# A change to a kernel

A Trainium2 kernel in raw Bass. Each change is traced through the code before it is run; then its result is given, and at the end why.

## The inputs

From the reference program:

~~~python
kernel_name = 'mk_adaln_ffn_d1_seqx_r4_2dda2a'
~~~

The reference program's inputs, by name, type and shape:

~~~text
x: float32 [32, 64, 1024]
itok_B_0_7: int32 [32]
L0_cond_W: float32 [1024, 1024]
L0_cond_Wr: float32 [8, 1024]
L0_cond_A: float32 [8, 16, 1024]
L0_cond_B: float32 [8, 1024, 16]
L0_ffn_lora_A: float32 [8, 16, 1024]
L0_ffn_lora_B: float32 [8, 1024, 16]
L0_ffn_W: float32 [1024, 1024]
L0_ffn_bias: float32 [1024]
L0_ffn_lora_weights: float32 [8]
~~~

## The kernel

This version passes the check below. Parts that the changes do not touch are left out, as marked.

~~~python
import concourse.bass as bass
from concourse import mybir
from contextlib import ExitStack
ROWS, D = 2048, 1024
P = 128
KD = D // P
KH = KD // 2
E, R = 8, 16
ER = E * R
HALF = 512
NH = D // HALF
SEQ = 64
HR = ER + E
SUBS = 2
PAIRS = ROWS // (SUBS * P)
LANG_BIAS = 5.0
SCALING = 2.0
BELOW = -3.0e38
RAW = 4
WARM_UP = 11
KB = 1024
PIECES = [("F00", 0), ("W0", 1), ("F01", 2), ("F02", 3), ("F03", 0), ("W1", 1), ("W2", 2),
          ("F10", 3), ("F11", 0), ("F12", 1), ("F13", 2),
          ("W3", 0), ("W4", 1), ("W5", 0), ("W6", 1), ("W7", 0), ("W8", 1)]
W_ROWS = [0, 4, 1, 5, 2, 6, 3, 8, 7]
W_SLOT = [0, 1, 2, 0, 1, 0, 1, 0, 1]
FT_BANK = [4, 5, 6, 7, 1, 2, 3, 4, 5, 6, 7, 1, 4, 5, 6, 7]
BLOCKS = [(0, 0), (1, 0), (2, 0), (0, 1), (1, 1), (2, 1), (3, 0), (3, 1), (4, 0), (4, 1), (5, 0), (5, 1),
          (6, 0), (6, 1), (7, 0), (8, 0), (8, 1), (7, 1)]
M_BANK = [0, 2, 1, 3, 4, 5] + [n % 6 for n in range(6, len(BLOCKS))]
B11, B21, B22, BF = "B11", "B21", "B22", "BF"
B12 = "B12"
def what_block(n):
    j, h = BLOCKS[n]
    d = W_ROWS[j]
    if d == KD:
        return BF, h
    return (((B11, B12), (B21, B22))[d // KH][h], d % KH)
ACT_READS = {B11: ("hi", "raw"), B21: ("hi", "raw"), B12: ("raw",), B22: ("hi",), BF: ("hi",)}
DVE_READS = {B11: ("lo",), B21: ("lo",), B12: ("t1",), B22: ("lo", "t3"), BF: ("lo",)}
ACT_AFTER, DVE_AFTER = {}, {}
# ... lines 42 to 46 left out
def act_reads_to(n):
    return ACT_AFTER[what_block(n), ACT_READS[what_block(n)[0]][-1]]
def dve_reads_to(n):
    return DVE_AFTER[what_block(n), DVE_READS[what_block(n)[0]][-1]]
T_ORDER = ("T1", "T3", "T2", "T4")
def t_done(name, p):
    return len(T_ORDER) * p + T_ORDER.index(name) + 1
A_KINDS = ("A11", "A12", "A21", "A22")
SPLIT_KINDS = ("A11", "A12", "A22")
S_KINDS = ("S1", "S2", "S3", "S4")
PRODUCTS = ("P1", "P2", "P3", "P4", "P5", "P6", "P7")
LEFT = {"P1": "A11", "P2": "A12", "P3": "S4", "P4": "A22", "P5": "S1", "P6": "S2", "P7": "S3"}
RIGHT = {"P1": B11, "P2": B21, "P3": B22, "P4": "T4", "P5": "T1", "P6": "T2", "P7": "T3"}
def adaln_ffn(nc, xt, xn, ids, w_blocks, wr, a, lora_a, lora_b, ffn_w, bias, lora_weights, out):
    f32, f32r, i32 = mybir.dt.float32, mybir.dt.float32r, mybir.dt.int32
    ALU = mybir.AluOpType
    ACT = mybir.ActivationFunctionType
    AX = mybir.AxisListType
    slot_of, loaded = {}, {}
    fills = [0] * RAW
    for name, slot in PIECES:
        fills[slot] += 1
        slot_of[name], loaded[name] = slot, 16 * fills[slot]
    ctx = ExitStack()
    with ctx:
        def sb(name, shape, dt=f32):
            return ctx.enter_context(nc.sbuf_tensor(name, shape, dt))
        def sem(name):
            return ctx.enter_context(nc.semaphore(name))
        ident = sb("ident", [P, P])
# ... lines 77 to 98 left out
        arena = sb("arena", [P, 201 * KB // 4])
        def at(name, kb, shape, dt=f32):
            return nc.alloc_sbuf_tensor_at(name, shape, dt, offset=base + int(kb * KB))
        T_AT = [12, 40, 68, 96]
        D_AT = [0, 28, 56, 84]
        direct = [at(f"direct{p}", D_AT[p], [P, 2, 3, HALF], f32r) for p in range(KH)]
        diff = [at(f"diff{p}", T_AT[p], [P, 2, 4, HALF], f32r) for p in range(KH)]
        f_hi = [at(f"f{h}_hi", 96 + 32 * h, [P, KD, HALF], f32r) for h in range(NH)]
        f_lo = [at(f"f{h}_lo", 112 + 32 * h, [P, KD, HALF], f32r) for h in range(NH)]
# ... lines 108 to 116 left out
        X_AT = {"A22b": 160, "S2": 164, "A11": 168, "A12": 172, "A22a": 180,
                "S1": 144, "S3": 148, "S4": 152}
        x_op = {k: at(f"x_{k}", kb, [P, 2, KH, P], f32r) for k, kb in X_AT.items()}
        raw = [at(f"raw{s}", 184 + 4 * s, [P, 1024]) for s in range(RAW)]
        x_raw = {k: at(f"raw_{k}", 184 + 2 * i, [P, HALF]) for i, k in enumerate(A_KINDS)}
        bf = at("bf", 192, [P, NH, 2, HALF], f32r)
        m_raw = [at(f"m_raw{p}", kb, [P, 4, HALF]) for p, kb in enumerate((68, 76, 176))]
        m_raw.append(m_raw[2])
        M_SLOT = {"T2": 0, B11: 0, "T4": 1, B21: 1, "T3": 2, B12: 2, "T1": 3}
        lora = at("lora", 56, [P, 4, HALF])
        af_hi, af_lo = at("af_hi", 40, [P, D], f32r), at("af_lo", 44, [P, D], f32r)
        bf_hi, bf_lo = at("bf_hi", 48, [P, D], f32r), at("bf_lo", 52, [P, D], f32r)
        AF_STAGE, BF_STAGE = [0, 2], [1, 3]
        halves = [slice(h * HALF, (h + 1) * HALF) for h in range(NH)]
        s_raw = {k: at(f"raw_{k}", kb, [P, HALF]) for k, kb in (("S1", 176), ("S2", 178), ("S3", 124.5), ("S4", 116.5))}
        def op_of(kind, q):
            return x_op[f"A22{'ab'[q % 2]}" if kind == "A22" else kind]
        ps = ctx.enter_context(nc.psum_tensor("ps", [P, 8, 512], f32))
        H_BANK, T_BANK = [6, 7], 7
        A_BANK, B_BANK, C_BANK = 0, 1, 2
        raw_loaded = [sem(f"raw_loaded{s}") for s in range(RAW)]
# ... lines 138 to 140 left out
        ids_loaded, bias_loaded = sem("ids_loaded"), sem("bias_loaded")
        x_loaded = {k: sem(f"x_loaded_{k}") for k in A_KINDS}
        nat_loaded = [sem(f"nat_loaded{b}") for b in range(2)]
        stored = [sem(f"stored{b}") for b in range(2)]
        af_hi_done, af_lo_done = sem("af_hi_done"), sem("af_lo_done")
        bf_hi_done, bf_lo_done = sem("bf_hi_done"), sem("bf_lo_done")
        ft_product, ft_added, ft_hi_done = sem("ft_product"), sem("ft_added"), sem("ft_hi_done")
        ft0_even_lo, ft0_odd_lo, ft1_lo = sem("ft0_even_lo"), sem("ft0_odd_lo"), sem("ft1_lo")
        w_hi_done, w_lo_done, w_front_lo = sem("w_hi_done"), sem("w_lo_done"), sem("w_front_lo")
        m_product, m_act_read, m_dve_read = sem("m_product"), sem("m_act_read"), sem("m_dve_read")
        t2_raw, t4_raw = sem("t2_raw"), sem("t4_raw")
        t_hi_done, t_lo_done = sem("t_hi_done"), sem("t_lo_done")
        ident_zero, ident_ready = sem("ident_zero"), sem("ident_ready")
        rank_ready, ids_ready, lang_hit, lang_ready = (sem(n) for n in ("rank_ready", "ids_ready", "lang_hit",
                                                                        "lang_ready"))
        x_hi_done = {k: sem(f"x_hi_{k}") for k in SPLIT_KINDS + S_KINDS}
        x_lo_done = {k: sem(f"x_lo_{k}") for k in SPLIT_KINDS + S_KINDS}
        s_summed = {k: sem(f"summed_{k}") for k in S_KINDS}
        product_done = {k: sem(f"done_{k}") for k in PRODUCTS}
        rank11, rank21, rank22, rank12 = (sem(f"rank{n}") for n in (11, 21, 22, 12))
# ... lines 161 to 177 left out
        def _(sp):
            dram = {f"W{n}": w_blocks[d] for n, d in enumerate(W_ROWS)}
            dram |= {f"F{h}{q}": ffn_w[h, q] for h in range(NH) for q in range(KD // 2)}
            def load_low_rank(h):
                sp.dma_start(lora[:, AF_STAGE[h], :], lora_a[:, halves[h]]).then_inc(af_loaded[h], 16)
                sp.dma_start(lora[:, BF_STAGE[h], :], lora_b[:, halves[h]]).then_inc(bf_loaded[h], 16)
                if h == 0:
                    sp.dma_start(coef[:, :], lora_weights.rearrange("(e a) -> e a", a=1)
                                 .unsqueeze(1).to_broadcast([E, R, 1])).then_inc(coef_loaded, 16)
            ended = {"F03": [(ft0_even_lo, 1), (ft0_odd_lo, 1)], "W1": [(w_lo_done, 1), (w_front_lo, 1)],
                     "W2": [(ft0_even_lo, 2), (ft0_odd_lo, 2)], "F10": [(ft0_even_lo, 3), (ft0_odd_lo, 3)],
                     "F11": [(ft0_even_lo, 4), (ft0_odd_lo, 4)], "F12": [(w_lo_done, 2), (w_front_lo, 2)],
                     "F13": [(w_lo_done, 3)], "W3": [(ft1_lo, 4)], "W4": [(ft1_lo, 6)],
                     "W5": [(w_lo_done, 4)], "W6": [(w_lo_done, 5)], "W7": [(w_lo_done, 6)], "W8": [(w_lo_done, 7)]}
            load_low_rank(0)
            for name, slot in PIECES:
                for s, count in ended.get(name, []):
                    sp.wait_ge(s, count)
                sp.dma_start(raw[slot][:, :], dram[name]).then_inc(raw_loaded[slot], 16)
                if name == "F00":
                    load_low_rank(1)
# ... lines 199 to 202 left out
            def load_x(kind, q):
                sp.dma_start(x_raw[kind][:, :], xt[4 * q + A_KINDS.index(kind)]).then_inc(x_loaded[kind], 16)
            def load_nat(q):
                for s in range(SUBS):
                    sp.dma_start(x_nat[:, q % 2, s, :], xn[SUBS * q + s]).then_inc(nat_loaded[q % 2], 16)
            def store(q, n, made):
                s, h = n // 10 - 1, n % 10 - 1
                sp.wait_ge(c_done[n], made)
                sp.dma_start(out[SUBS * q + s, :, halves[h]], x_nat[:, q % 2, s, halves[h]]).then_inc(stored[q % 2], 16)
            sp.wait_ge(w_lo_done, 8)
            load_x("A11", 0)
            load_x("A12", 0)
            sp.wait_ge(w_lo_done, 9)
            load_x("A21", 0)
            load_x("A22", 0)
# ... lines 218 to 251 left out
            for b in range(2):
                sp.wait_ge(stored[b], 64 * PAIRS // 2)
        @block.scalar
        def _(act):
            def hi_af(h):
                act.wait_ge(af_loaded[h], 16)
                nc.scalar.activation(af_hi[:, halves[h]], lora[:, AF_STAGE[h], :], ACT.Copy).then_inc(af_hi_done, 1)
            def hi_bf(h):
                act.wait_ge(coef_loaded, 16)
                act.wait_ge(bf_loaded[h], 16)
                nc.scalar.activation(bf_hi[:, halves[h]], lora[:, BF_STAGE[h], :], ACT.Copy, scale=coef[:, 0:1])\
                  .then_inc(bf_hi_done, 1)
            def hi_ft(h, *chunks):
                for c in chunks:
                    act.wait_ge(ft_added, KD * h + c + 1)
                    nc.scalar.activation(f_hi[h][:, c, :], raw[slot_of[f"F{h}{c // 2}"]][:, halves[c % 2]],
                                         ACT.Copy).then_inc(ft_hi_done, 1)
            def hi_w(n):
                slot = slot_of[f"W{n}"]
                act.wait_ge(raw_loaded[slot], loaded[f"W{n}"])
                if n >= 3:
                    act.wait_ge(m_product, {3: 4, 4: 5, 5: 8, 6: 10, 7: 12, 8: 14}[n])
                nc.scalar.activation(w_hi[W_SLOT[n]][:, :, :].rearrange("p c n -> p (c n)"), raw[slot][:, :],
                                     ACT.Copy).then_inc(w_hi_done, 1)
            def read_block(n):
                kind, p = what_block(n)
                src = ps[:, M_BANK[n], :]
                act.wait_ge(m_product, n + 1)
                for what in ACT_READS[kind]:
                    if what == "raw":
                        if p == 3:
                            act.wait_ge(t_lo_done, t_done({B11: "T2", B21: "T4", B12: "T3"}[kind], 2))
                        dst = m_raw[p][:, M_SLOT[kind], :]
                    elif kind == BF:
                        dst = bf[:, p, 0, :]
                    else:
                        dst = direct[p][:, 0, (B11, B21, B22).index(kind), :]
                    nc.scalar.activation(dst, src, ACT.Copy).then_inc(m_act_read, 1)
            def hi_t(p, *names):
                for name in names:
                    if p == 2:
                        act.wait_ge(t_lo_done, t_done("T4", 1))
                    if p == 3:
                        act.wait_ge(m_product, 16)
                    if name in ("T1", "T3"):
                        act.wait_ge(m_dve_read, DVE_AFTER[(B12, p), "t1"] if name == "T1" else DVE_AFTER[(B22, p), "t3"])
                    else:
                        act.wait_ge(t2_raw if name == "T2" else t4_raw, p + 1)
                    nc.scalar.activation(diff[p][:, 0, T_ORDER.index(name), :], m_raw[p][:, M_SLOT[name], :],
                                         ACT.Copy).then_inc(t_hi_done, 1)
            def hi_x(kind, q):
                if kind in A_KINDS:
                    act.wait_ge(x_loaded[kind], 16 * (q + 1))
                else:
                    act.wait_ge(s_summed[kind], q + 1)
                user = next(k for k in PRODUCTS if LEFT[k] == kind)
                back = 2 if kind == "A22" else 1
                if q >= back:
                    act.wait_ge(product_done[user], q - back + 1)
                nc.scalar.activation(op_of(kind, q)[:, 0, :, :].rearrange("p c n -> p (c n)"),
                                     (x_raw | s_raw)[kind][:, :], ACT.Copy).then_inc(x_hi_done[kind], 1)
            def set_banks(q):
                b, c = (ps[:, 3 * (q % 2) + n, :] for n in (B_BANK, C_BANK))
                if q < 2:
                    act.wait_ge(m_dve_read, dve_reads_to(12 + 3 * q + B_BANK))
                else:
                    act.wait_ge(c_done[21], q - 1)
                if q == 1:
                    act.wait_ge(bf_diff_made, 1)
                act.wait_ge(bias_ready, 1)
                nc.scalar.activation(b, bias_row[:, halves[0]], ACT.Copy).then_inc(b_set, 1)
                if q < 2:
                    act.wait_ge(m_dve_read, dve_reads_to(12 + 3 * q + C_BANK))
                else:
                    act.wait_ge(c_done[12], q - 1)
                nc.scalar.activation(c, bias_row[:, halves[1]], ACT.Copy).then_inc(c_set, 1)
            hi_af(0)
            hi_bf(0)
            hi_af(1)
            hi_ft(0, 0, 1)
            hi_bf(1)
            hi_w(0)
            hi_ft(0, 2, 3, 4, 5, 6, 7)
            hi_w(1)
            hi_w(2)
            read_block(0)
            hi_ft(1, 0, 1, 2, 3)
            read_block(1)
            hi_ft(1, 4, 5, 6, 7)
            read_block(2)
            read_block(3)
            hi_w(3)
            hi_t(0, "T1")
            read_block(4)
# ... lines 346 to 368 left out
            read_block(16)
            act.wait_ge(m_product, 17)
            hi_x("A11", 0)
            hi_x("A12", 0)
            hi_t(3, "T3", "T2", "T4")
            act.wait_ge(t_lo_done, t_done("T4", 3))
            hi_x("A22", 0)
            read_block(17)
# ... lines 377 to 379 left out
            def exp_of_gap(q):
                act.wait_ge(gap_ready, q + 1)
                nc.scalar.activation(expo[:, :], gap[:, :], ACT.Exp).then_inc(expo_ready, 1)
            def hi_g(q):
                act.wait_ge(g_turned, q + 1)
                if q >= 1:
                    act.wait_ge(rank21, q)
                nc.scalar.activation(g_hi[:, :], ps[:, T_BANK, 0:SUBS * P], ACT.Copy).then_inc(g_hi_done, 1)
            for q in range(PAIRS):
                hi_x("S4", q)
                if q == 0:
# ... lines 391 to 395 left out
                    set_banks(1)
                    act.wait_ge(bf_diff_made, 2)
                    nc.scalar.activation(bf_diff[:, 0, :], bf_diff_raw[:, :], ACT.Copy).then_inc(bf_diff_hi_done, 1)
                    hi_x("S2", 1)
                    hi_x("S1", 1)
# ... lines 401 to 413 left out
                    hi_x("S3", q + 1)
        @block.gpsimd
        def _(pool):
            def lo(dst, src, hi, hi_ready, count, done):
                pool.wait_ge(hi_ready, count)
                nc.gpsimd.tensor_tensor(dst, src, hi.bitcast(f32), ALU.subtract).then_inc(done, 1)
            def lo_ft(h, c, done):
                lo(f_lo[h][:, c, :], raw[slot_of[f"F{h}{c // 2}"]][:, halves[c % 2]], f_hi[h][:, c, :],
                   ft_hi_done, KD * h + c + 1, done)
            def lo_w(n, start=0):
                lo(w_lo[W_SLOT[n]][:, start:, :].rearrange("p c n -> p (c n)"), raw[slot_of[f"W{n}"]][:, start * P:],
                   w_hi[W_SLOT[n]][:, start:, :].rearrange("p c n -> p (c n)"), w_hi_done, n + 1, w_lo_done)
            nc.gpsimd.memset(ident[:, :], 0.0).then_inc(ident_zero, 1)
            pool.wait_ge(ident_zero, 1)
            nc.gpsimd.affine_select(out=ident[:, :], in_=ident[:, :], compare_op=ALU.not_equal, fill=1.0,
                                    base=0, pattern=[[-1, P]], channel_multiplier=1).then_inc(ident_ready, 1)
            lo_ft(0, 0, ft0_even_lo)
            lo_w(0, start=KH)
            for c in (2, 4, 6):
                lo_ft(0, c, ft0_even_lo)
            lo_w(1, start=KH)
            lo_w(2)
            for c in range(KD):
                lo_ft(1, c, ft1_lo)
            lo_w(3)
            for n in range(4, KD + 1):
                lo_w(n)
        @block.vector
        def _(dve):
            mult, add, sub, eq = ALU.mult, ALU.add, ALU.subtract, ALU.is_equal
            def lo_af(h):
                dve.wait_ge(af_hi_done, h + 1)
                nc.vector.tensor_tensor(af_lo[:, halves[h]], lora[:, AF_STAGE[h], :],
                                        af_hi[:, halves[h]].bitcast(f32), sub).then_inc(af_lo_done, 1)
            def lo_bf(h):
                dve.wait_ge(bf_hi_done, h + 1)
                nc.vector.scalar_tensor_tensor(out=bf_lo[:, halves[h]], in0=lora[:, BF_STAGE[h], :],
                                               scalar=coef[:, 0:1], in1=bf_hi[:, halves[h]].bitcast(f32),
                                               op0=mult, op1=sub).then_inc(bf_lo_done, 1)
            def add_ft(h, *chunks):
                for c in chunks:
                    piece = f"F{h}{c // 2}"
                    half = raw[slot_of[piece]][:, halves[c % 2]]
                    dve.wait_ge(raw_loaded[slot_of[piece]], loaded[piece])
                    dve.wait_ge(ft_product, KD * h + c + 1)
                    nc.vector.scalar_tensor_tensor(out=half, in0=ps[:, FT_BANK[KD * h + c], :], scalar=SCALING,
                                                   in1=half, op0=mult, op1=add).then_inc(ft_added, 1)
            def lo_ft0(c):
                dve.wait_ge(ft_hi_done, c + 1)
                nc.vector.tensor_tensor(f_lo[0][:, c, :], raw[slot_of[f"F0{c // 2}"]][:, halves[c % 2]],
                                        f_hi[0][:, c, :].bitcast(f32), sub).then_inc(ft0_odd_lo, 1)
            def lo_w_front(n):
                dve.wait_ge(w_hi_done, n + 1)
                nc.vector.tensor_tensor(w_lo[W_SLOT[n]][:, 0:KH, :].rearrange("p c n -> p (c n)"),
                                        raw[slot_of[f"W{n}"]][:, 0:KH * P],
                                        w_hi[W_SLOT[n]][:, 0:KH, :].rearrange("p c n -> p (c n)").bitcast(f32),
                                        sub).then_inc(w_front_lo, 1)
            def read_block(n):
                kind, p = what_block(n)
                src = ps[:, M_BANK[n], :]
                for what in DVE_READS[kind]:
                    if what == "lo":
                        dve.wait_ge(m_act_read, act_reads_to(n))
                        if kind == BF:
                            hi, dst = bf[:, p, 0, :], bf[:, p, 1, :]
                        else:
                            hi, dst = (direct[p][:, i, (B11, B21, B22).index(kind), :] for i in range(2))
                        nc.vector.tensor_tensor(dst, src, hi.bitcast(f32), sub).then_inc(m_dve_read, 1)
                    elif what == "t1":
                        dve.wait_ge(m_act_read, ACT_AFTER[(B12, p), "raw"])
                        if p == 3:
                            dve.wait_ge(t_lo_done, t_done("T1", 2))
                        nc.vector.tensor_tensor(m_raw[p][:, M_SLOT["T1"], :], src, m_raw[p][:, M_SLOT[B11], :], sub)\
                          .then_inc(m_dve_read, 1)
                    else:
                        b12 = m_raw[p][:, M_SLOT[B12], :]
                        nc.vector.tensor_tensor(b12, src, b12, sub).then_inc(m_dve_read, 1)
            def lo_t(p, *names):
                for name in names:
                    i = T_ORDER.index(name)
                    dve.wait_ge(t_hi_done, t_done(name, p))
                    nc.vector.tensor_tensor(diff[p][:, 1, i, :], m_raw[p][:, M_SLOT[name], :],
                                            diff[p][:, 0, i, :].bitcast(f32), sub).then_inc(t_lo_done, 1)
            def t2(p):
                dve.wait_ge(m_dve_read, DVE_AFTER[(B22, p), "t3"])
                dve.wait_ge(m_act_read, ACT_AFTER[(B11, p), "raw"])
                b11, t3 = m_raw[p][:, M_SLOT[B11], :], m_raw[p][:, M_SLOT["T3"], :]
                nc.vector.tensor_tensor(b11, t3, b11, add).then_inc(t2_raw, 1)
            def t4(p):
                dve.wait_ge(t2_raw, p + 1)
                dve.wait_ge(m_act_read, ACT_AFTER[(B21, p), "raw"])
                b21 = m_raw[p][:, M_SLOT[B21], :]
                nc.vector.tensor_tensor(b21, b21, m_raw[p][:, M_SLOT["T2"], :], sub).then_inc(t4_raw, 1)
            def s3(q):
                dve.wait_ge(x_loaded["A11"], 16 * (q + 1))
                dve.wait_ge(x_loaded["A21"], 16 * (q + 1))
                if q >= 1:
                    dve.wait_ge(x_lo_done["S3"], q)
                nc.vector.tensor_tensor(s_raw["S3"][:, :], x_raw["A11"][:, :], x_raw["A21"][:, :], sub)\
                  .then_inc(s_summed["S3"], 1)
            def s1(q):
                dve.wait_ge(x_loaded["A22"], 16 * (q + 1))
                if q >= 1:
                    dve.wait_ge(x_lo_done["S1"], q)
                nc.vector.tensor_tensor(s_raw["S1"][:, :], x_raw["A21"][:, :], x_raw["A22"][:, :], add)\
                  .then_inc(s_summed["S1"], 1)
            def s2(q):
                dve.wait_ge(s_summed["S1"], q + 1)
                if q >= 1:
                    dve.wait_ge(x_lo_done["S2"], q)
                nc.vector.tensor_tensor(s_raw["S2"][:, :], s_raw["S1"][:, :], x_raw["A11"][:, :], sub)\
                  .then_inc(s_summed["S2"], 1)
            def s4(q):
                dve.wait_ge(x_loaded["A12"], 16 * (q + 1))
                dve.wait_ge(s_summed["S2"], q + 1)
                if q >= 1:
                    dve.wait_ge(x_lo_done["S4"], q)
                nc.vector.tensor_tensor(s_raw["S4"][:, :], x_raw["A12"][:, :], s_raw["S2"][:, :], sub)\
                  .then_inc(s_summed["S4"], 1)
            def lo_x(kind, q):
                dve.wait_ge(x_hi_done[kind], q + 1)
                hi, dst = (op_of(kind, q)[:, i, :, :].rearrange("p c n -> p (c n)") for i in range(2))
                nc.vector.tensor_tensor(dst, (x_raw | s_raw)[kind][:, :], hi.bitcast(f32), sub)\
                  .then_inc(x_lo_done[kind], 1)
            lo_af(0)
            lo_bf(0)
            add_ft(0, 0, 1)
            lo_af(1)
            lo_ft0(1)
            lo_bf(1)
            add_ft(0, 2, 3)
            lo_w_front(0)
            add_ft(0, 4)
            lo_ft0(3)
            add_ft(0, 5, 6)
            lo_ft0(5)
            add_ft(0, 7)
            lo_ft0(7)
            lo_w_front(1)
            read_block(0)
            add_ft(1, 0, 1, 2, 3)
            read_block(1)
            add_ft(1, 4, 5, 6, 7)
            read_block(2)
            for e in range(E):
                ins = nc.vector.memset(rank[:, :, e:e + 1], float(E - e))
            ins.then_inc(rank_ready, 1)
            dve.wait_ge(ids_loaded, 16 * P // SEQ)
            nc.vector.tensor_scalar(ids_rank[:, :], ids_raw[:, :], -1.0, float(E), mult, add).then_inc(ids_ready, 1)
            dve.wait_ge(rank_ready, 1)
            dve.wait_ge(ids_ready, 1)
# ... lines 565 to 567 left out
            dve.wait_ge(lang_hit, 1)
            nc.vector.tensor_scalar(lang[:, :, :], lang[:, :, :], LANG_BIAS, None, mult).then_inc(lang_ready, 1)
            read_block(3)
            lo_t(0, "T1")
# ... lines 572 to 611 left out
            def spread(v):
                return v.unsqueeze(2).to_broadcast([P, SUBS, E])
# ... lines 614 to 627 left out
            def choose_two(q):
                for s in range(SUBS):
                    dve.wait_ge(h_product[s], q + 1)
                nc.vector.tensor_tensor(logits[:, :, :], ps[:, H_BANK[0]:H_BANK[0] + SUBS, ER:HR],
                                        lang[:, SUBS * q:SUBS * (q + 1), :], add).then_inc(logits_ready, 1)
                dve.wait_ge(logits_ready, q + 1)
                choose(q, 0, logits)
                nc.vector.scalar_tensor_tensor(out=rest[:, :, :], in0=first[:, :, :], scalar=BELOW,
                                               in1=logits[:, :, :], op0=mult, op1=add).then_inc(rest_ready, 1)
                dve.wait_ge(rest_ready, q + 1)
                choose(q, 1, rest)
                nc.vector.tensor_tensor(gap[:, :], top[:, 1, :], top[:, 0, :], sub).then_inc(gap_ready, 1)
            def gate(q):
                dve.wait_ge(expo_ready, q + 1)
# ... lines 642 to 666 left out
            def add_bank(q, n, bank, done):
                quarter = x_nat[:, q % 2, n // 10 - 1, halves[n % 10 - 1]]
                nc.vector.tensor_tensor(quarter, ps[:, 3 * (q % 2) + bank, :], quarter, add).then_inc(done, 1)
            def add_p1(q):
                dve.wait_ge(nat_loaded[q % 2], 32 * (q // 2 + 1))
                dve.wait_ge(product_done["P1"], q + 1)
                add_bank(q, 11, B_BANK, with_p1)
            def add_p6(q):
                dve.wait_ge(product_done["P6"], q + 1)
                add_bank(q, 12, B_BANK, with_p6)
            def add_p5(q):
                dve.wait_ge(product_done["P5"], q + 1)
                add_bank(q, 22, C_BANK, with_p5)
            def lo_g(q):
                dve.wait_ge(g_hi_done, q + 1)
                nc.vector.tensor_tensor(g_lo[:, :], ps[:, T_BANK, 0:SUBS * P], g_hi[:, :].bitcast(f32), sub)\
                  .then_inc(g_lo_done, 1)
# ... lines 684 to 743 left out
                add_bank(q, 21, B_BANK, c_done[21])
        @block.tensor
        def _(pe):
            def ft(h, *chunks):
                for c in chunks:
                    n = KD * h + c
                    before = [m for m in range(n) if FT_BANK[m] == FT_BANK[n]]
                    if before:
                        pe.wait_ge(ft_added, before[-1] + 1)
                    cols, dst = slice(c * P, (c + 1) * P), ps[:, FT_BANK[n], :]
                    pe.wait_ge(bf_hi_done, h + 1)
                    pe.wait_ge(af_hi_done, c // 4 + 1)
                    nc.tensor.matmul(dst, af_hi[:, cols], bf_hi[:, halves[h]], start=True, stop=False)
                    pe.wait_ge(af_lo_done, c // 4 + 1)
                    nc.tensor.matmul(dst, af_lo[:, cols], bf_hi[:, halves[h]], start=False, stop=False)
                    pe.wait_ge(bf_lo_done, h + 1)
                    nc.tensor.matmul(dst, af_hi[:, cols], bf_lo[:, halves[h]], start=False, stop=True)\
                      .then_inc(ft_product, 1)
            def m_block(n, arriving=False, two_makers=False):
                j, h = BLOCKS[n]
                hi, lo, dst = w_hi[W_SLOT[j]], w_lo[W_SLOT[j]], ps[:, M_BANK[n], :]
                before = [m for m in range(n) if M_BANK[m] == M_BANK[n]]
                if before:
                    pe.wait_ge(m_act_read, act_reads_to(before[-1]))
                    pe.wait_ge(m_dve_read, dve_reads_to(before[-1]))
                if j >= 2 and h == 0:
                    pe.wait_ge(w_lo_done, j + 1)
                for c in range(KD):
                    if arriving and h == 0:
                        if c in (2, 4):
                            ft(1, c // 2 + 1)
                        pe.wait_ge(ft_hi_done, c + 1)
                    if two_makers and c % KH == 0:
                        pe.wait_ge(w_lo_done if c else w_front_lo, j + 1)
                    if arriving and h == 1:
                        pe.wait_ge(ft1_lo, c + 1)
                    nc.tensor.matmul(dst, lo[:, c, :], f_hi[h][:, c, :], start=(c == 0), stop=False)
                    if arriving and h == 0:
                        pe.wait_ge(ft0_odd_lo if c % 2 else ft0_even_lo, c // 2 + 1)
                    nc.tensor.matmul(dst, hi[:, c, :], f_lo[h][:, c, :], start=False, stop=False)
                for c in range(KD):
                    ins = nc.tensor.matmul(dst, hi[:, c, :], f_hi[h][:, c, :], start=False, stop=(c == KD - 1))
                ins.then_inc(m_product, 1)
            pe.wait_ge(ident_ready, 1)
            for _ in range(WARM_UP):
                nc.tensor.matmul(ps[:, 7, 0:P], ident[:, :], ident[:, :], start=True, stop=True)
            ft(0, *range(KD))
            ft(1, 0, 1)
            m_block(0, arriving=True, two_makers=True)
            pe.wait_ge(ft_added, KD)
            m_block(1, two_makers=True)
            ft(1, *range(4, KD))
            pe.wait_ge(ft_added, KD + 4)
            m_block(2)
            pe.wait_ge(ft_added, NH * KD)
            m_block(3, arriving=True)
            for n in range(4, len(BLOCKS)):
                m_block(n)
            def right(name, c, i):
                if name in T_ORDER:
                    return diff[c][:, i, T_ORDER.index(name), :]
                return direct[c][:, i, (B11, B21, B22).index(name), :]
            def features(q):
                for s in range(SUBS):
                    dst = ps[:, H_BANK[s], 0:HR]
                    for c in range(KD):
# ... lines 810 to 818 left out
                        ins = nc.tensor.matmul(dst, x_raw[kind][:, k * P:(k + 1) * P], aw[:, c, :],
                                               start=(c == 0), stop=(c == KD - 1))
                    ins.then_inc(h_product[s], 1)
            def product(q, name, bank, first):
                x, dst = op_of(LEFT[name], q), ps[:, 3 * (q % 2) + bank, :]
                pe.wait_ge(x_lo_done[LEFT[name]], q + 1)
                n = 0
                for terms in (((1, 0), (0, 1)), ((0, 0),)):
                    for c in range(KH):
                        for i, j in terms:
                            ins = nc.tensor.matmul(dst, x[:, i, c, :], right(RIGHT[name], c, j),
                                                   start=(first and n == 0), stop=(n == 3 * KH - 1),
                                                   skip_group_check=True)
                            n += 1
                ins.then_inc(product_done[name], 1)
            def low_rank(q, g, factor, bank, done):
                dst, cols = ps[:, 3 * (q % 2) + bank, :], slice(g * P, (g + 1) * P)
                pe.wait_ge(g_lo_done, q + 1)
                nc.tensor.matmul(dst, g_lo[:, cols], factor[0], start=False, stop=False, skip_group_check=True)
                nc.tensor.matmul(dst, g_hi[:, cols], factor[1], start=False, stop=False, skip_group_check=True)
                nc.tensor.matmul(dst, g_hi[:, cols], factor[0], start=False, stop=True, skip_group_check=True)\
                  .then_inc(done, 1)
            bf1, bf2 = ([bf[:, h, i, :] for i in range(2)] for h in range(NH))
            bf12 = [bf_diff[:, i, :] for i in range(2)]
            def turn(q):
                pe.wait_ge(gh_ready, q + 1)
                for g in range(SUBS):
                    ins = nc.tensor.transpose(ps[:, T_BANK, g * P:(g + 1) * P], gh[:, g, :], ident[:, :])
                ins.then_inc(g_turned, 1)
            for q in range(PAIRS):
                pe.wait_ge(b_set, q + 1)
                product(q, "P1", B_BANK, False)
# ... lines 851 to 855 left out
                if q == 0:
                    pe.wait_ge(aw_loaded, 32)
                    features(0)
                    pe.wait_ge(t_lo_done, t_done("T4", KH - 1))
                pe.wait_ge(with_p1, q + 1)
                product(q, "P6", B_BANK, False)
# ... lines 862 to 882 left out
def kernel(x, itok_B_0_7, L0_cond_W, L0_cond_Wr, L0_cond_A, L0_cond_B, L0_ffn_lora_A, L0_ffn_lora_B, L0_ffn_W,
# ... lines 884 to 906 left out
    for name, v in arrays.items():
        v = np.ascontiguousarray(v)
        given[f"in_{name}"] = v
        args.append(nc.dram_tensor(f"in_{name}", v.shape, mybir.dt.from_np(v.dtype), kind="ExternalInput").ap())
    args.append(nc.dram_tensor("out_t", (ROWS // P, P, D), mybir.dt.float32, kind="ExternalOutput").ap())
# ... lines 912 to 915 left out
~~~

## The check

Each version is built for the chip and then run in the instruction-level simulator with its race detector on. The run must end, and the outputs must be finite and agree with the reference within bounds. A version can fail by a data race, a semaphore race, a deadlock, NaN or inf, wrong values, a read of memory that it has not written, or a refusal by the build. The simulator fills memory that was never written with NaN and refuses most reads of bytes that still belong to an earlier tile.

## Change 1, to the kernel above

~~~diff
--- before.py
+++ after.py
@@ -17,14 +17,14 @@
 SCALING = 2.0
 BELOW = -3.0e38
 RAW = 4
-WARM_UP = 11
+WARM_UP = (5, 6, 7, 1, 2, 3, 4, 5, 6, 7)
 KB = 1024
 PIECES = [("F00", 0), ("W0", 1), ("F01", 2), ("F02", 3), ("F03", 0), ("W1", 1), ("W2", 2),
           ("F10", 3), ("F11", 0), ("F12", 1), ("F13", 2),
           ("W3", 0), ("W4", 1), ("W5", 0), ("W6", 1), ("W7", 0), ("W8", 1)]
 W_ROWS = [0, 4, 1, 5, 2, 6, 3, 8, 7]
 W_SLOT = [0, 1, 2, 0, 1, 0, 1, 0, 1]
-FT_BANK = [4, 5, 6, 7, 1, 2, 3, 4, 5, 6, 7, 1, 4, 5, 6, 7]
+FT_BANK = [4, 5, 6, 7, 1, 2, 3, 4, 5, 6, 7, 3, 4, 5, 6, 7]
 BLOCKS = [(0, 0), (1, 0), (2, 0), (0, 1), (1, 1), (2, 1), (3, 0), (3, 1), (4, 0), (4, 1), (5, 0), (5, 1),
           (6, 0), (6, 1), (7, 0), (8, 0), (8, 1), (7, 1)]
 M_BANK = [0, 2, 1, 3, 4, 5] + [n % 6 for n in range(6, len(BLOCKS))]
@@ -58,7 +58,7 @@
 LEFT = {"P1": "A11", "P2": "A12", "P3": "S4", "P4": "A22", "P5": "S1", "P6": "S2", "P7": "S3"}
 RIGHT = {"P1": B11, "P2": B21, "P3": B22, "P4": "T4", "P5": "T1", "P6": "T2", "P7": "T3"}
 def adaln_ffn(nc, xt, xn, ids, w_blocks, wr, a, lora_a, lora_b, ffn_w, bias, lora_weights, out):
-    f32, f32r, i32 = mybir.dt.float32, mybir.dt.float32r, mybir.dt.int32
+    f32, f32r, i32, bf16 = mybir.dt.float32, mybir.dt.float32r, mybir.dt.int32, mybir.dt.bfloat16
     ALU = mybir.AluOpType
     ACT = mybir.ActivationFunctionType
     AX = mybir.AxisListType
@@ -124,6 +124,7 @@
         m_raw.append(m_raw[2])
         M_SLOT = {"T2": 0, B11: 0, "T4": 1, B21: 1, "T3": 2, B12: 2, "T1": 3}
         lora = at("lora", 56, [P, 4, HALF])
+        nothing = at("nothing", 68, [P, HALF], bf16)
         af_hi, af_lo = at("af_hi", 40, [P, D], f32r), at("af_lo", 44, [P, D], f32r)
         bf_hi, bf_lo = at("bf_hi", 48, [P, D], f32r), at("bf_lo", 52, [P, D], f32r)
         AF_STAGE, BF_STAGE = [0, 2], [1, 3]
@@ -144,13 +145,14 @@
         stored = [sem(f"stored{b}") for b in range(2)]
         af_hi_done, af_lo_done = sem("af_hi_done"), sem("af_lo_done")
         bf_hi_done, bf_lo_done = sem("bf_hi_done"), sem("bf_lo_done")
-        ft_product, ft_added, ft_hi_done = sem("ft_product"), sem("ft_added"), sem("ft_hi_done")
-        ft0_even_lo, ft0_odd_lo, ft1_lo = sem("ft0_even_lo"), sem("ft0_odd_lo"), sem("ft1_lo")
+        ft_set, ft_product, ft_hi_done, ft_lo_done = (sem(n) for n in ("ft_set", "ft_product", "ft_hi_done",
+                                                                       "ft_lo_done"))
         w_hi_done, w_lo_done, w_front_lo = sem("w_hi_done"), sem("w_lo_done"), sem("w_front_lo")
         m_product, m_act_read, m_dve_read = sem("m_product"), sem("m_act_read"), sem("m_dve_read")
         t2_raw, t4_raw = sem("t2_raw"), sem("t4_raw")
         t_hi_done, t_lo_done = sem("t_hi_done"), sem("t_lo_done")
         ident_zero, ident_ready = sem("ident_zero"), sem("ident_ready")
+        nothing_ready, warmed_up = sem("nothing_ready"), sem("warmed_up")
         rank_ready, ids_ready, lang_hit, lang_ready = (sem(n) for n in ("rank_ready", "ids_ready", "lang_hit",
                                                                         "lang_ready"))
         x_hi_done = {k: sem(f"x_hi_{k}") for k in SPLIT_KINDS + S_KINDS}
@@ -184,10 +186,9 @@
                 if h == 0:
                     sp.dma_start(coef[:, :], lora_weights.rearrange("(e a) -> e a", a=1)
                                  .unsqueeze(1).to_broadcast([E, R, 1])).then_inc(coef_loaded, 16)
-            ended = {"F03": [(ft0_even_lo, 1), (ft0_odd_lo, 1)], "W1": [(w_lo_done, 1), (w_front_lo, 1)],
-                     "W2": [(ft0_even_lo, 2), (ft0_odd_lo, 2)], "F10": [(ft0_even_lo, 3), (ft0_odd_lo, 3)],
-                     "F11": [(ft0_even_lo, 4), (ft0_odd_lo, 4)], "F12": [(w_lo_done, 2), (w_front_lo, 2)],
-                     "F13": [(w_lo_done, 3)], "W3": [(ft1_lo, 4)], "W4": [(ft1_lo, 6)],
+            ended = {"F03": [(ft_set, 2)], "W1": [(w_lo_done, 1), (w_front_lo, 1)], "W2": [(ft_set, 4)],
+                     "F10": [(ft_set, 6)], "F11": [(ft_set, 8)], "F12": [(w_lo_done, 2), (w_front_lo, 2)],
+                     "F13": [(w_lo_done, 3)], "W3": [(ft_set, KD + 4)], "W4": [(ft_set, KD + 6)],
                      "W5": [(w_lo_done, 4)], "W6": [(w_lo_done, 5)], "W7": [(w_lo_done, 6)], "W8": [(w_lo_done, 7)]}
             load_low_rank(0)
             for name, slot in PIECES:
@@ -255,17 +256,29 @@
         def _(act):
             def hi_af(h):
                 act.wait_ge(af_loaded[h], 16)
-                nc.scalar.activation(af_hi[:, halves[h]], lora[:, AF_STAGE[h], :], ACT.Copy).then_inc(af_hi_done, 1)
+                nc.scalar.activation(af_hi[:, halves[h]], lora[:, AF_STAGE[h], :], ACT.Copy, scale=SCALING)\
+                  .then_inc(af_hi_done, 1)
             def hi_bf(h):
                 act.wait_ge(coef_loaded, 16)
                 act.wait_ge(bf_loaded[h], 16)
                 nc.scalar.activation(bf_hi[:, halves[h]], lora[:, BF_STAGE[h], :], ACT.Copy, scale=coef[:, 0:1])\
                   .then_inc(bf_hi_done, 1)
+            def set_ft(h, *chunks):
+                for c in chunks:
+                    n, piece = KD * h + c, f"F{h}{c // 2}"
+                    before = [m for m in range(n) if FT_BANK[m] == FT_BANK[n]]
+                    if before:
+                        act.wait_ge(ft_lo_done, before[-1] + 1)
+                    if n == 0:
+                        act.wait_ge(warmed_up, 1)
+                    act.wait_ge(raw_loaded[slot_of[piece]], loaded[piece])
+                    nc.scalar.activation(ps[:, FT_BANK[n], :], raw[slot_of[piece]][:, halves[c % 2]], ACT.Copy)\
+                      .then_inc(ft_set, 1)
             def hi_ft(h, *chunks):
                 for c in chunks:
-                    act.wait_ge(ft_added, KD * h + c + 1)
-                    nc.scalar.activation(f_hi[h][:, c, :], raw[slot_of[f"F{h}{c // 2}"]][:, halves[c % 2]],
-                                         ACT.Copy).then_inc(ft_hi_done, 1)
+                    act.wait_ge(ft_product, KD * h + c + 1)
+                    nc.scalar.activation(f_hi[h][:, c, :], ps[:, FT_BANK[KD * h + c], :], ACT.Copy)\
+                      .then_inc(ft_hi_done, 1)
             def hi_w(n):
                 slot = slot_of[f"W{n}"]
                 act.wait_ge(raw_loaded[slot], loaded[f"W{n}"])
@@ -327,15 +340,26 @@
                 nc.scalar.activation(c, bias_row[:, halves[1]], ACT.Copy).then_inc(c_set, 1)
             hi_af(0)
             hi_bf(0)
+            set_ft(0, 0, 1)
             hi_af(1)
-            hi_ft(0, 0, 1)
             hi_bf(1)
+            hi_ft(0, 0)
+            set_ft(0, 2)
+            hi_ft(0, 1)
+            set_ft(0, 3)
             hi_w(0)
-            hi_ft(0, 2, 3, 4, 5, 6, 7)
+            set_ft(0, 4)
+            hi_ft(0, 2)
+            set_ft(0, 5)
+            hi_ft(0, 3)
+            set_ft(0, 6, 7)
+            hi_ft(0, 4, 5, 6, 7)
             hi_w(1)
+            set_ft(1, 0, 1, 2, 3)
             hi_w(2)
             read_block(0)
             hi_ft(1, 0, 1, 2, 3)
+            set_ft(1, 4, 5, 6, 7)
             read_block(1)
             hi_ft(1, 4, 5, 6, 7)
             read_block(2)
@@ -417,9 +441,6 @@
             def lo(dst, src, hi, hi_ready, count, done):
                 pool.wait_ge(hi_ready, count)
                 nc.gpsimd.tensor_tensor(dst, src, hi.bitcast(f32), ALU.subtract).then_inc(done, 1)
-            def lo_ft(h, c, done):
-                lo(f_lo[h][:, c, :], raw[slot_of[f"F{h}{c // 2}"]][:, halves[c % 2]], f_hi[h][:, c, :],
-                   ft_hi_done, KD * h + c + 1, done)
             def lo_w(n, start=0):
                 lo(w_lo[W_SLOT[n]][:, start:, :].rearrange("p c n -> p (c n)"), raw[slot_of[f"W{n}"]][:, start * P:],
                    w_hi[W_SLOT[n]][:, start:, :].rearrange("p c n -> p (c n)"), w_hi_done, n + 1, w_lo_done)
@@ -427,41 +448,28 @@
             pool.wait_ge(ident_zero, 1)
             nc.gpsimd.affine_select(out=ident[:, :], in_=ident[:, :], compare_op=ALU.not_equal, fill=1.0,
                                     base=0, pattern=[[-1, P]], channel_multiplier=1).then_inc(ident_ready, 1)
-            lo_ft(0, 0, ft0_even_lo)
             lo_w(0, start=KH)
-            for c in (2, 4, 6):
-                lo_ft(0, c, ft0_even_lo)
             lo_w(1, start=KH)
-            lo_w(2)
-            for c in range(KD):
-                lo_ft(1, c, ft1_lo)
-            lo_w(3)
-            for n in range(4, KD + 1):
+            for n in range(2, KD + 1):
                 lo_w(n)
         @block.vector
         def _(dve):
             mult, add, sub, eq = ALU.mult, ALU.add, ALU.subtract, ALU.is_equal
             def lo_af(h):
                 dve.wait_ge(af_hi_done, h + 1)
-                nc.vector.tensor_tensor(af_lo[:, halves[h]], lora[:, AF_STAGE[h], :],
-                                        af_hi[:, halves[h]].bitcast(f32), sub).then_inc(af_lo_done, 1)
+                nc.vector.scalar_tensor_tensor(out=af_lo[:, halves[h]], in0=lora[:, AF_STAGE[h], :], scalar=SCALING,
+                                               in1=af_hi[:, halves[h]].bitcast(f32), op0=mult, op1=sub)\
+                  .then_inc(af_lo_done, 1)
             def lo_bf(h):
                 dve.wait_ge(bf_hi_done, h + 1)
                 nc.vector.scalar_tensor_tensor(out=bf_lo[:, halves[h]], in0=lora[:, BF_STAGE[h], :],
                                                scalar=coef[:, 0:1], in1=bf_hi[:, halves[h]].bitcast(f32),
                                                op0=mult, op1=sub).then_inc(bf_lo_done, 1)
-            def add_ft(h, *chunks):
+            def lo_ft(h, *chunks):
                 for c in chunks:
-                    piece = f"F{h}{c // 2}"
-                    half = raw[slot_of[piece]][:, halves[c % 2]]
-                    dve.wait_ge(raw_loaded[slot_of[piece]], loaded[piece])
-                    dve.wait_ge(ft_product, KD * h + c + 1)
-                    nc.vector.scalar_tensor_tensor(out=half, in0=ps[:, FT_BANK[KD * h + c], :], scalar=SCALING,
-                                                   in1=half, op0=mult, op1=add).then_inc(ft_added, 1)
-            def lo_ft0(c):
-                dve.wait_ge(ft_hi_done, c + 1)
-                nc.vector.tensor_tensor(f_lo[0][:, c, :], raw[slot_of[f"F0{c // 2}"]][:, halves[c % 2]],
-                                        f_hi[0][:, c, :].bitcast(f32), sub).then_inc(ft0_odd_lo, 1)
+                    dve.wait_ge(ft_hi_done, KD * h + c + 1)
+                    nc.vector.tensor_tensor(f_lo[h][:, c, :], ps[:, FT_BANK[KD * h + c], :],
+                                            f_hi[h][:, c, :].bitcast(f32), sub).then_inc(ft_lo_done, 1)
             def lo_w_front(n):
                 dve.wait_ge(w_hi_done, n + 1)
                 nc.vector.tensor_tensor(w_lo[W_SLOT[n]][:, 0:KH, :].rearrange("p c n -> p (c n)"),
@@ -535,25 +543,19 @@
                 hi, dst = (op_of(kind, q)[:, i, :, :].rearrange("p c n -> p (c n)") for i in range(2))
                 nc.vector.tensor_tensor(dst, (x_raw | s_raw)[kind][:, :], hi.bitcast(f32), sub)\
                   .then_inc(x_lo_done[kind], 1)
+            nc.vector.memset(nothing[:, :], 0.0).then_inc(nothing_ready, 1)
             lo_af(0)
             lo_bf(0)
-            add_ft(0, 0, 1)
             lo_af(1)
-            lo_ft0(1)
             lo_bf(1)
-            add_ft(0, 2, 3)
+            lo_ft(0, 0, 1)
             lo_w_front(0)
-            add_ft(0, 4)
-            lo_ft0(3)
-            add_ft(0, 5, 6)
-            lo_ft0(5)
-            add_ft(0, 7)
-            lo_ft0(7)
+            lo_ft(0, 2, 3, 4, 5, 6, 7)
             lo_w_front(1)
             read_block(0)
-            add_ft(1, 0, 1, 2, 3)
+            lo_ft(1, 0, 1, 2, 3)
             read_block(1)
-            add_ft(1, 4, 5, 6, 7)
+            lo_ft(1, 4, 5, 6, 7)
             read_block(2)
             for e in range(E):
                 ins = nc.vector.memset(rank[:, :, e:e + 1], float(E - e))
@@ -747,18 +749,18 @@
             def ft(h, *chunks):
                 for c in chunks:
                     n = KD * h + c
-                    before = [m for m in range(n) if FT_BANK[m] == FT_BANK[n]]
-                    if before:
-                        pe.wait_ge(ft_added, before[-1] + 1)
                     cols, dst = slice(c * P, (c + 1) * P), ps[:, FT_BANK[n], :]
                     pe.wait_ge(bf_hi_done, h + 1)
                     pe.wait_ge(af_hi_done, c // 4 + 1)
-                    nc.tensor.matmul(dst, af_hi[:, cols], bf_hi[:, halves[h]], start=True, stop=False)
+                    pe.wait_ge(ft_set, n + 1)
+                    nc.tensor.matmul(dst, af_hi[:, cols], bf_hi[:, halves[h]], start=False, stop=False,
+                                     skip_group_check=True)
                     pe.wait_ge(af_lo_done, c // 4 + 1)
-                    nc.tensor.matmul(dst, af_lo[:, cols], bf_hi[:, halves[h]], start=False, stop=False)
+                    nc.tensor.matmul(dst, af_lo[:, cols], bf_hi[:, halves[h]], start=False, stop=False,
+                                     skip_group_check=True)
                     pe.wait_ge(bf_lo_done, h + 1)
-                    nc.tensor.matmul(dst, af_hi[:, cols], bf_lo[:, halves[h]], start=False, stop=True)\
-                      .then_inc(ft_product, 1)
+                    nc.tensor.matmul(dst, af_hi[:, cols], bf_lo[:, halves[h]], start=False, stop=True,
+                                     skip_group_check=True).then_inc(ft_product, 1)
             def m_block(n, arriving=False, two_makers=False):
                 j, h = BLOCKS[n]
                 hi, lo, dst = w_hi[W_SLOT[j]], w_lo[W_SLOT[j]], ps[:, M_BANK[n], :]
@@ -770,32 +772,28 @@
                     pe.wait_ge(w_lo_done, j + 1)
                 for c in range(KD):
                     if arriving and h == 0:
-                        if c in (2, 4):
-                            ft(1, c // 2 + 1)
                         pe.wait_ge(ft_hi_done, c + 1)
                     if two_makers and c % KH == 0:
                         pe.wait_ge(w_lo_done if c else w_front_lo, j + 1)
                     if arriving and h == 1:
-                        pe.wait_ge(ft1_lo, c + 1)
+                        pe.wait_ge(ft_lo_done, KD + c + 1)
                     nc.tensor.matmul(dst, lo[:, c, :], f_hi[h][:, c, :], start=(c == 0), stop=False)
                     if arriving and h == 0:
-                        pe.wait_ge(ft0_odd_lo if c % 2 else ft0_even_lo, c // 2 + 1)
+                        pe.wait_ge(ft_lo_done, c + 1)
                     nc.tensor.matmul(dst, hi[:, c, :], f_lo[h][:, c, :], start=False, stop=False)
                 for c in range(KD):
                     ins = nc.tensor.matmul(dst, hi[:, c, :], f_hi[h][:, c, :], start=False, stop=(c == KD - 1))
                 ins.then_inc(m_product, 1)
-            pe.wait_ge(ident_ready, 1)
-            for _ in range(WARM_UP):
-                nc.tensor.matmul(ps[:, 7, 0:P], ident[:, :], ident[:, :], start=True, stop=True)
+            pe.wait_ge(nothing_ready, 1)
+            for bank in WARM_UP:
+                ins = nc.tensor.matmul(ps[:, bank, :], nothing[:, 0:P], nothing[:, :], start=True, stop=True)
+            ins.then_inc(warmed_up, 1)
             ft(0, *range(KD))
-            ft(1, 0, 1)
             m_block(0, arriving=True, two_makers=True)
-            pe.wait_ge(ft_added, KD)
+            ft(1, *range(KH))
             m_block(1, two_makers=True)
-            ft(1, *range(4, KD))
-            pe.wait_ge(ft_added, KD + 4)
+            ft(1, *range(KH, KD))
             m_block(2)
-            pe.wait_ge(ft_added, NH * KD)
             m_block(3, arriving=True)
             for n in range(4, len(BLOCKS)):
                 m_block(n)
@@ -841,6 +839,8 @@
             bf1, bf2 = ([bf[:, h, i, :] for i in range(2)] for h in range(NH))
             bf12 = [bf_diff[:, i, :] for i in range(2)]
             def turn(q):
+                if q == 0:
+                    pe.wait_ge(ident_ready, 1)
                 pe.wait_ge(gh_ready, q + 1)
                 for g in range(SUBS):
                     ins = nc.tensor.transpose(ps[:, T_BANK, g * P:(g + 1) * P], gh[:, g, :], ident[:, :])
~~~

### Trace

1. The diff, hunk by hunk.
 - `WARM_UP` becomes a bank list. `FT_BANK[11]` goes from 1 to 3. `bf16` and `nothing` (68 KiB, 1 KiB) are added.
 - Semaphores: `ft_set`, `ft_lo_done`, `nothing_ready`, `warmed_up` arrive; `ft_added`, `ft0_even_lo`, `ft0_odd_lo`, `ft1_lo` go.
 - `ended`: raw-slot refills wait on `ft_set`.
 - ACT: `hi_af` scales by 2, `set_ft` seeds a bank with F, `hi_ft` reads PSUM, and the calls are reordered.
 - Pool loses all F low parts.
 - DVE: `lo_af` scales, `lo_ft` reads PSUM, `nothing` is memset, `add_ft` goes.
 - PE: `ft` uses `start=False` and waits `ft_set`. `m_block` waits `ft_lo_done`. Three `ft_added` waits go. The warm-up writes banks 1 to 7. `turn(0)` waits `ident_ready`.

2. Does the seed survive `start=False`? The Trainium skill's PSUM page says ScalarE writes do not touch the written bits, and a matmul without the first flag adds only where a bit is set. The warm-up runs `ps[:, bank, :]`, 512 columns and 128 partitions, with `start=True` on banks 5,6,7,1,2,3,4,5,6,7. That sets every bit of banks 1 to 7, and `FT_BANK` names only 1 to 7. Later `start=True` users also cover the full bank, so the bits stay set. The seed is kept.

3. Does a warm-up write hit a seed? `act.wait_ge(warmed_up, 1)` stands before n = 0. The increment is on the last warm-up matmul, and that page says matmuls complete in program order. Later seeds follow on the same ACT queue. Closed.

4. `nothing` occupies 68 to 69 KiB and is memset by DVE, with PE behind `nothing_ready`. `m_raw0` also starts at 68. Its first write is ACT's `read_block(0)` behind `m_product` 1, after the warm-up on PE. `diff2` comes later still. The `w_hi`/`w_lo` placements are in left-out lines, so they are not judged. The bf16 matmul operands share one dtype and write fp32 PSUM, which is legal.

5. Values: `af_hi` = round(2A), `af_lo` = 2A − `af_hi`, and the product adds 2A·B onto F. The old code computed 2·(A·B) + F. They match. The high and low parts both read the same PSUM sum.

6. Raw slots. F03 reuses slot 0 after F00's two reads (`ft_set` 2). W2 reuses slot 2 after F01 (4). F10 follows F02 (6), F11 follows F03 (8), W3 follows F11's n = 10, 11 (12), and W4 follows F12's n = 12, 13 (14). Only ACT's `set_ft` now reads F from raw, so each count suffices.

7. Deadlock? ACT seeds n = 0, 1, then `hi_bf(1)`, then waits product 1. PE needs `af_lo` and `bf_lo` 1, and DVE supplies both first. n = 7 (bank 4) needs `ft_lo_done` 1, made from `hi_ft(0,0)`, which is earlier on ACT. DVE's `lo_w_front(0)` needs `hi_w(0)`, which sits before `set_ft(0,4)`. n = 8, 9, 10 need 2, 3, 4. n = 11 in bank 3 has predecessor n = 6 and needs 7. `m_block(0)` needs `ft_lo_done` 8 and `w_front_lo` 1, both reachable. F12 needs `w_front_lo` 2, which precedes DVE's `read_block(0)`. n = 15 needs 11, which DVE reaches before `read_block(1)`. No cycle appears.

8. Bank handover from F to M blocks, one by one.
 - Block 0 uses bank 0, which has no F user.
 - Block 1 uses bank 2, last F user n = 5. Block 0's wait for `ft_lo_done` 8 orders it.
 - Block 2 uses bank 1, last F user now n = 4. The same wait covers it.
 - Block 3 uses bank 3, and its last F user is now n = 11, read by `hi_ft(1,3)` and then `lo_ft(1,3)`, which makes `ft_lo_done` 12.

9. What does PE hold when block 3 starts? `before` for `M_BANK` 3 is empty. `BLOCKS[3]` is (0,1), so `j >= 2` is false. With `arriving` and h = 1, the wait before c = 0 is `pe.wait_ge(ft_lo_done, KD + c + 1)`, which is 9. Then `matmul(dst, ..., start=(c == 0))` writes all of bank 3. Count 12 is demanded only at c = 3.

10. Can another chain deliver 12 earlier? PE's `ft(1, 4..7)` waits `ft_set` up to 16. For those seeds ACT waits on earlier bank users: n = 12 (bank 4, user 7) at 8, n = 13 (bank 5, user 8) at 9, n = 14 (bank 6, user 9) at 10, n = 15 (bank 7, user 10) at 11. The best knowledge is 11, one short. `hi_ft(1,3)` stands before these seeds on ACT's strict FIFO queue, so the high read is covered, but the DVE read is not.

11. Other candidates: block 1 waits `w_front_lo` 2 and `w_lo_done` 2, and block 2 waits `w_lo_done` 3. `w_front_lo` 2 comes from DVE's `lo_w_front(1)`, which stands before `lo_ft(1,0)`. Pool's `lo_w(2)` hangs on `w_hi_done` 3, and ACT's `hi_w(2)` comes before `hi_ft(1,0)`. The SP chain for W2 and F13 waits for at most `ft_set` 8, `w_front_lo` 2 and `w_lo_done` 3. None follows DVE's twelfth low read. The deleted `pe.wait_ge(ft_added, NH * KD)` has no equivalent replacement.

12. So DVE's `tensor_tensor(f_lo[1][:, 3, :], ps[:, 3, :], ...)` and PE's first write of block 3 into bank 3 are unordered. Block 2's 24 matmuls probably let the read finish first in time, but that is duration, not order. The PSUM page asks for semaphore guarding per bank.

13. Remaining places. Block 4 in bank 4 (last F user n = 12) and block 5 in bank 5 (n = 13) follow block 3's c = 7 wait for 16, so they close. `turn(0)` waits `ident_ready` before the visible transposes. `bf` at 192 KiB covers raw slots 2 and 3, and is written only by much later blocks on ACT, after `set_ft` has read F10 and F13.

14. Forecast: seeding, values and slot reuse hold up. The one fault is the missing order in PSUM bank 3 between the low read of F chunk n = 11 and block 3. A detector that follows semaphore order should report it as a data race. The remaining doubt is that the simulated timing separates the two accesses widely.

Verdict before the run: it fails with a data race (chance of passing: 17 in 100).

### Result

The version failed with a data race.

~~~text
PsumBankConflict: PSUM bank conflict (core 0): PE WRITE(ps) and the earlier DVE READ(ps) both use PSUM bank 3, partitions 0-31, and nothing orders them: the earlier instruction is DVE instruction #20 and engine PE is only synchronized with DVE instructions through #19.
Prior Instruction I-842 : DVE TensorTensor wait:S[ft_hi_done]>=12 out=[dt.float32r@f1_lo_60_set+1536:[[4096, 128], [1, 512]]] in=[dt.float32@ps_set+1536:[[4096, 128], [1, 512]], dt.float32@f1_hi_58_set+1536:[[4096, 128], [1, 512]]] op=AluOpType.subtract  update:S[ft_lo_done]++1
Current Instruction I-1935 :  PE Matmult wait:S[ft_lo_done]>=9 out=[dt.float32@ps_set+1536:[[4096, 128], [1, 512]]] in=[dt.float32r@f1_hi_58_set:[[4096, 128], [1, 512]], dt.float32r@w0_lo_71_set:[[1024, 128], [1, 128]]] start_tensor_calc=True stop_tensor_calc=False tile_size=(128, 128) tile_position=(0, 0) 
~~~

## Trying a fix

Steps 9 to 12 found this. The PE write is block 3's first matmul, waiting `ft_lo_done` 9; the earlier read is `lo_ft(1, 3)`, waiting `ft_hi_done` 12, in bank 3. PE needs `ft_lo_done` 12 before block 3, which one wait there supplies while keeping the new bank.

~~~diff
--- before.py
+++ after.py
@@ -795,4 +795,5 @@
             ft(1, *range(KH, KD))
             m_block(2)
+            pe.wait_ge(ft_lo_done, KD + KH)
             m_block(3, arriving=True)
             for n in range(4, len(BLOCKS)):
~~~

The wait for 12 puts the DVE read of n = 11 before block 3 starts. DVE reaches that count before its `read_block(1)`, and the products of n = 8 to 11 precede block 1 on PE, so no cycle arises. Block 4 and block 5 stay covered by the later wait for 16. What remains is a second fault the first one hid, perhaps in memory placed by left-out lines. Chance of passing: 88 in 100.

The patched version passed the check.

The pass confirms that PE now holds `ft_lo_done` 12 before block 3's first write, and that the build and values hold in the simulator; the patched version was not run on a chip. The patch cures the fault and keeps the new bank list. It gives up the overlap of block 3's c = 0 to 2 steps with DVE's low read of n = 11. Putting `FT_BANK[11]` back to 1 would not do by itself: block 2 writes bank 1, and PE would start it without `ft_lo_done` 12.

## Why change 1 failed

The deciding rule comes from the PSUM page of the Trainium skill: accesses of two engines to one bank and quadrant must be ordered. Before the change n = 11 sat in bank 1 behind block 2's `pe.wait_ge(ft_added, KD + 4)`, and block 3 had `pe.wait_ge(ft_added, NH * KD)`. On a chip an actual overlap would raise `PSUM_COLLISION` or spoil data. Block 2's 24 matmuls likely keep the two apart (not run).

The trace in hindsight. Steps 8 to 10 decided it. Three side remarks are false. Step 2: "Later `start=True` users also cover the full bank"; `features` starts its sums on only `0:HR` (136 columns) of banks 6 and 7, which does no harm to the F seeds because it runs after all of them. Step 1: "Three `ft_added` waits go" on PE; four go, for `before[-1] + 1`, `KD`, `KD + 4` and `NH * KD`. Step 13: `bf` "is written only by much later blocks on ACT"; DVE's `read_block` also writes `bf[:, p, 1, :]`. Step 4 set the `w_hi`/`w_lo` placements aside as left out. The patched version's pass settles, for the simulator, the open doubts on seeding with `start=False`, the raw-slot counts and deadlock.

To carry over. When a change moves PSUM chunks between banks or drops waits, find each bank's last old reader and compare its count with what the next writer holds at its first matmul, by its own waits or through another engine's, not at a later loop step.
